# A change to a kernel

A Trainium2 kernel in raw Bass. Each change is traced through the code before it is run; then its result is given, and at the end why.

## The inputs

The reference program's inputs, by name, type and shape:

~~~text
x: float32 [8, 512, 1024]
ctx_2048: float32 [8, 512, 1024]
g_xattn: float32 [1]
g_ffn: float32 [1]
L0_xattn_ssm_kernel: float32 [64, 1024]
L0_xattn_D: float32 [64]
L0_ffn_G: float32 [1024, 8]
L0_ffn_gate_w: float32 [8, 128, 1024]
L0_ffn_up_w: float32 [8, 128, 1024]
L0_ffn_down_w: float32 [8, 1024, 128]
L0_ffn_lora_A: float32 [8, 16, 1024]
L0_ffn_lora_B: float32 [8, 1024, 16]
~~~

## The kernel

This version passes the check below. Parts that the changes do not touch are left out, as marked.

~~~python
from contextlib import ExitStack
import concourse.bass as bass
from concourse import mybir
F32 = mybir.dt.float32
F32R = mybir.dt.float32r
ALU = mybir.AluOpType
ACT = mybir.ActivationFunctionType
AX = mybir.AxisListType
P = 128
B, CH, L = 8, 512, 1024
HD = 8
NH = CH // HD
HT = 2
CT = HT * HD
NT = CH // CT
NC = L // P
IB = HD * B
WR = IB + IB // 2
ND = 4
YC = ND * IB + IB // 2
# ... lines 21 to 24 left out
KW = L + P
KS = KW - 3 * P
TW, SW = 6 * P, 5 * P
NP = NC // 2
ORDER = (1, 2, 3, 0)
EPS = 1e-5
HALF = 512
E, F, R = 8, 128, 16
# ... lines 33 to 46 left out
def keep_busy(nc, out, weights, moving, count):
    for _ in range(count):
        nc.tensor.matmul(out, weights, moving, start=True, stop=True)
def view(ap, dims, shift=0):
    return bass.AP(tensor=ap.tensor, offset=ap.offset + shift, ap=[list(ap.ap[0])] + [list(d) for d in dims])
class Constants:
    def __init__(self, nc, ctx, g_xattn, g_ffn, ident, order, utri, ones, iota, grid, number):
# ... lines 54 to 60 left out
        self.first = [(self.ident, ident), (self.g_xattn, g_xattn)]
        self.later = [(self.g_ffn, g_ffn), (self.order, order), (self.utri, utri), (self.ones, ones), (self.iota, iota),
                      (self.grid, grid), (self.number, number)]
def attend(nc, logits, constants, x_d, c_d, k_d, dskip_d, ag_d, w_d, khi_d, klo_d, kshi_d, kslo_d, out_d, normed_d, whi_d, wlo_d):
    ctx = ExitStack()
    with ctx:
        sb = lambda n, s, dt=F32: ctx.enter_context(nc.sbuf_tensor(n, s, dt))
        sem = lambda n: ctx.enter_context(nc.semaphore(n))
# ... lines 69 to 71 left out
        cT = [sb(f"cT{p}", [P, HT, NC, WR]) for p in range(2)]
        qT = [sb(f"qT{p}", [P, HT, NC, WR]) for p in range(2)]
        kv = sb("kv", [P, NC, YC])
        kvhi = [sb(f"kvhi{h}", [P, NC, YC], F32R) for h in range(HT)]
        kvlo = [sb(f"kvlo{h}", [P, NC, YC], F32R) for h in range(HT)]
        diff = sb("diff", [P, 2, YC])
        diff_hi = [sb(f"diff_hi{h}", [P, 2, YC], F32R) for h in range(HT)]
        diff_lo = [sb(f"diff_lo{h}", [P, 2, YC], F32R) for h in range(HT)]
        t_hi = [sb(f"t_hi{h}", [P, TW], F32R) for h in range(HT)]
        t_lo = [sb(f"t_lo{h}", [P, TW], F32R) for h in range(HT)]
        u_hi = [sb(f"u_hi{h}", [P, SW], F32R) for h in range(HT)]
        common = [sb(f"common{h}", [P, 2, YC]) for h in range(HT)]
        u_lo = [sb(f"u_lo{h}", [P, SW], F32R) for h in range(HT)]
# ... lines 85 to 87 left out
        krow = z[0][0:NH].rearrange("p a c -> p (a c)")[:, 0:KW]
        ksum = z[1][0:NH].rearrange("p a c -> p (a c)")[:, 0:KS]
        flat_hi = kvhi[1][0:NH].rearrange("p c y -> p (c y)")
        flat_lo = kvlo[1][0:NH].rearrange("p c y -> p (c y)")
        krow_hi, ksum_hi = flat_hi[:, 0:KW], flat_hi[:, KW:KW + KS]
        krow_lo, ksum_lo = flat_lo[:, 0:KW], flat_lo[:, KW:KW + KS]
        n2 = [sb(f"n2{p}", [P, L]) for p in range(2)]
        n2_parts = sb("n2_parts", [P, NC, 2, P], F32R)
        ag = sb("ag", [P, NC, E])
        gated = sb("gated", [P, 2 * P])
        ag_parts = sb("ag_parts", [P, NC, 2, E], F32R)
# ... lines 99 to 101 left out
        epsc = sb("epsc", [P, 1])
        sum1 = sb("sum1", [P, 1])
        square1 = sb("square1", [P, 1])
        sd = sb("sd", [P, 1])
# ... lines 106 to 108 left out
        sum2 = sb("sum2", [P, 1])
        square2 = sb("square2", [P, 1])
        sd2 = sb("sd2", [P, 1])
        rs2 = sb("rs2", [P, 1])
        nb2 = sb("nb2", [P, 1])
        low2 = sb("low2", [P, 1])
        Y = [ctx.enter_context(nc.psum_tensor(f"Y{s}", [P, 2, HALF], F32)) for s in range(2)]
        OP = ctx.enter_context(nc.psum_tensor("OP", [P, L], F32))
        XP = ctx.enter_context(nc.psum_tensor("XP", [P, L], F32))
        shared_y = view(OP[:], [[HALF, 2], [1, YC]])
        later_in = sem("later_in")
        const_in = sem("const_in")
        k_in = sem("k_in")
# ... lines 122 to 128 stand in the diff
        c_in = [sem(f"c_in{p}") for p in range(2)]
        t_in = [sem(f"t_in{h}") for h in range(HT)]
        kv_done = sem("kv_done")
        kvhi_done = sem("kvhi_done")
        kvlo_done = [sem(f"kvlo_done{h}") for h in range(HT)]
        square_done = sem("square_done")
        diff_done, diffhi_done = sem("diff_done"), sem("diffhi_done")
        difflo_done = [sem(f"difflo_done{h}") for h in range(HT)]
        shared_ready, common_done = sem("shared_ready"), sem("common_done")
        joined = sem("joined")
        y_ready = sem("y_ready")
        z_done = sem("z_done")
        z_zero = sem("z_zero")
# ... lines 142 to 154 left out
        o_ready = sem("o_ready")
        res_done = sem("res_done")
        x_out = [sem(f"x_out{p}") for p in range(2)]
        st_done = sem("st_done")
        sd_done = sem("sd_done")
        xn_done = sem("xn_done")
        xt_ready = sem("xt_ready")
        q_done = sem("q_done")
        def kernel_window(d, n, row, width):
            return bass.AP(tensor=d.tensor, offset=n * row, ap=[[1, P], [1, width]])
        stored = [lambda i: 8 * i, lambda i: 8 * i - 8]
        with nc.Block() as block:
            @block.sync
# ... lines 168 to 195 stand in the diff
                def body(i, p, first=False, last=False):
                    if not first and not last:
                        eng.wait_ge(kv_done, 4 * i)
                        eng.dma_start(cT[1 - p][:], c_d[i + 1]).then_inc(c_in[1 - p], 16)
                    if not first:
                        eng.wait_ge(res_done, i)
                    if not last:
                        eng.dma_start(x_nat[1 - p][:], x_d[i + 1]).then_inc(x_in[1 - p], 16)
                    if not first:
                        eng.dma_start(out_d[i - 1], x_new[1 - p][:]).then_inc(x_out[1 - p], 16)
                    if not last:
                        eng.wait_ge(y_ready, 8 * i + 4)
                        windows(2 * i + 2, 0)
                    if not first:
                        eng.wait_ge(n2_done, i)
                        eng.dma_start(normed_d[i - 1, :, 0:L], n2[1 - p][:]).then_inc(n2_out[1 - p], 16)
                    eng.wait_ge(wlo_done, i + 1)
                    if not last:
                        eng.dma_start(w_raw[:], w_d[i + 1]).then_inc(w_in, 16)
                    eng.dma_start(whi_d[i], w_hi[:].bitcast(F32)).then_inc(w_out, 16)
                    eng.dma_start(wlo_d[i], w_lo[:].bitcast(F32)).then_inc(w_out, 16)
                    if not last:
                        eng.wait_ge(y_ready, 8 * i + 8)
                        windows(2 * i + 3, 1)
                body(0, 0, first=True)
                body(1, 1)
                with eng.Fori(1, NT // 2 - 1) as k:
                    for p in range(2):
                        body(2 * k + p, p)
                body(NT - 2, 0)
                body(NT - 1, 1, last=True)
                eng.wait_ge(res_done, NT)
                eng.dma_start(out_d[NT - 1], x_new[1][:]).then_inc(x_out[1], 16)
                eng.wait_ge(n2_done, NT)
                eng.dma_start(normed_d[NT - 1, :, 0:L], n2[1][:]).then_inc(n2_out[1], 16)
                for p in range(2):
                    eng.wait_ge(x_out[p], 16 * (NT // 2))
                    eng.wait_ge(n2_out[p], 16 * (NT // 2))
                eng.wait_ge(w_out, 32 * NT)
                eng.wait_ge(later_in, 16 * len(constants.later))
            @block.gpsimd
# ... lines 237 to 243 stand in the diff
                        eng.wait_ge(diff_done, n)
                    c0 = half * (NC // 2)
                    cc = cT[p][:, h, c0:c0 + NC // 2, 0:IB]
                    o = kv[:, c0:c0 + NC // 2, 0:IB]
                    nc.gpsimd.tensor_tensor(view(o, [[YC, NC // 2], [IB, ND - 1], [1, IB]], IB),
                                            view(cc, [[WR, NC // 2], [0, ND - 1], [1, IB]]),
                                            view(cc, [[WR, NC // 2], [B, ND - 1], [1, IB]], B), ALU.mult)
                    nc.gpsimd.tensor_tensor(kv[:, c0:c0 + NC // 2, FULL:YC],
                                            cT[p][:, h, c0:c0 + NC // 2, 0:IB // 2],
# ... lines 253 to 268 stand in the diff
                                            ALU.subtract).then_inc(difflo_done[h], 1)
                def low_w(i):
                    eng.wait_ge(whi_done, i + 1)
                    nc.gpsimd.tensor_tensor(w_lo[:], w_raw[:], w_hi[:].bitcast(F32), ALU.subtract).then_inc(wlo_done, 1)
                def head(i, p, h, have):
                    products(i, h, 0, p, have)
# ... lines 275 to 284 stand in the diff
                    if not last:
                        head(i + 1, 1 - p, 0, 16 * (k + 1 + p))
                body(0, 0, 0)
                body(1, 1, 0)
                with eng.Fori(1, NT // 2 - 1) as k:
                    for p in range(2):
                        body(2 * k + p, p, k)
                body(NT - 2, 0, NT // 2 - 1)
                body(NT - 1, 1, NT // 2 - 1, last=True)
# ... lines 294 to 300 stand in the diff
                                             ACT.Square).then_inc(square_done, 1)
                def high_kv(n, h, half):
                    eng.wait_ge(kv_done, 2 * n + half + 1)
                    eng.wait_ge(square_done, 2 * n + half + 1)
# ... lines 305 to 311 stand in the diff
                def high_difference(n, h):
                    eng.wait_ge(diff_done, n + 1)
                    if not (isinstance(n, int) and n < HT):
                        eng.wait_ge(shared_ready, n - 1)
                    nc.scalar.copy(diff_hi[h][:], diff[:]).then_inc(diffhi_done, 1)
                def head(n, p, h):
                    squares(n, p, h)
                    high_kv(n, h, 0)
                    high_kv(n, h, 1)
                    high_difference(n, h)
                def take_common(n, h):
                    eng.wait_ge(shared_ready, n + 1)
# ... lines 324 to 335 stand in the diff
                    nc.scalar.activation(xn[:], x_nat[p][:], ACT.Square, bias=low[:, 0:1], accum_out=square1[:]).then_inc(sd_done, 1)
                    eng.wait_ge(sd_done, 5 * i + 3)
                    nc.scalar.activation(sd[:], square1[:], ACT.Sqrt, bias=epsc[:, 0:1], scale=1.0 / L).then_inc(sd_done, 1)
                def normalize(i, p):
                    eng.wait_ge(st_done, i + 1)
                    nc.scalar.activation(nb[:], low[:], ACT.Identity, scale=rs[:, 0:1]).then_inc(sd_done, 1)
                    eng.wait_ge(sd_done, 5 * i + 5)
                    nc.scalar.activation(xn[:], x_nat[p][:], ACT.Identity, bias=nb[:, 0:1], scale=rs[:, 0:1]).then_inc(xn_done, 1)
                def normalize2(i, p):
                    eng.wait_ge(n2st_done, i + 1)
                    nc.scalar.activation(nb2[:], low2[:], ACT.Identity, scale=rs2[:, 0:1]).then_inc(n2sd_done, 1)
                    eng.wait_ge(n2sd_done, 4 * i + 4)
                    nc.scalar.activation(n2[p][:], x_new[p][:], ACT.Identity, bias=nb2[:, 0:1], scale=rs2[:, 0:1]).then_inc(n2_done, 1)
                def take_q(i, p):
                    eng.wait_ge(xt_ready, i + 1)
                    if not (isinstance(i, int) and i < 2):
                        eng.wait_ge(z_done, 8 * (i - 1))
                    src = XP[:]
                    nc.scalar.copy(qT[p][:, :, :, 0:IB], view(src, [[IB, HT], [P, NC], [1, IB]]))
                    nc.scalar.copy(qT[p][:, :, :, IB:WR], view(src, [[IB, HT], [P, NC], [1, IB // 2]])) \
                        .then_inc(q_done, 1)
                def high_w(i):
                    eng.wait_ge(w_in, 16 * i + 16)
                    if not (isinstance(i, int) and i < 1):
                        eng.wait_ge(w_out, 32 * i)
                    nc.scalar.copy(w_hi[:], w_raw[:]).then_inc(whi_done, 1)
                def root2(i, p):
                    eng.wait_ge(res_done, i + 1)
                    nc.scalar.mul(low2[:], sum2[:], -1.0 / L).then_inc(n2sd_done, 1)
                    if not (isinstance(i, int) and i < 2):
# ... lines 366 to 369 left out
                                         accum_out=square2[:]).then_inc(n2sd_done, 1)
                    eng.wait_ge(n2sd_done, 4 * i + 2)
                    nc.scalar.activation(sd2[:], square2[:], ACT.Sqrt, bias=epsc[:, 0:1], scale=1.0 / L).then_inc(n2sd_done, 1)
                def high_n2(i):
                    eng.wait_ge(n2t_ready, i + 1)
                    if not (isinstance(i, int) and i < 1):
                        eng.wait_ge(ag_ready, i)
                    nc.scalar.copy(n2_parts[:, :, 0, :], XP[:].rearrange("p (c n) -> p c n", c=NC)).then_inc(n2hi_done, 1)
                def take_small(i):
                    eng.wait_ge(ag_ready, i + 1)
                    if isinstance(i, int) and i < 1:
                        eng.wait_ge(gated_zero, 1)
# ... lines 382 to 398 stand in the diff
                    if not first:
                        root2(i - 1, 1 - p)
                    high_w(i)
                    if not first:
                        normalize2(i - 1, 1 - p)
                    if not (isinstance(i, int) and i < 2):
                        take_small(i - 2)
                    if not last:
                        root(i + 1, 1 - p, 16 * (k + 1 + p))
                    take_common(2 * i + 1, 1)
                    if not last:
                        head(2 * i + 2, 1 - p, 0)
                    if not first:
                        high_n2(i - 1)
                    if not last:
                        normalize(i + 1, 1 - p)
                        take_q(i + 1, 1 - p)
                body(0, 0, 0, first=True)
                body(1, 1, 0)
                with eng.Fori(1, NT // 2 - 1) as k:
                    for p in range(2):
                        body(2 * k + p, p, k)
                body(NT - 2, 0, NT // 2 - 1)
                body(NT - 1, 1, NT // 2 - 1, last=True)
# ... lines 423 to 428 left out
            def _(eng):
                def multiply(i, p, h, n):
# ... lines 431 to 435 left out
                    if not (isinstance(i, int) and i == 0 and h == 0 and n < 2):
                        eng.wait_ge(sum_done, idx - 1)
                    y = Y[s][:, :, 0:YC]
                    if n in (1, 2):
                        eng.wait_ge(common_done, 2 * i + h + 1)
                        nc.vector.tensor_tensor(y, y, common[h][:], (ALU.add, ALU.subtract)[n - 1]).then_inc(joined, 1)
# ... lines 442 to 454 left out
                def total(i, p, h, n):
                    s, r = n % 2, ORDER[n]
                    eng.wait_ge(z_done, 8 * i + 4 * h + n + 1)
                    if h == 0 and n == 0 and not (isinstance(i, int) and i < 2):
# ... lines 459 to 462 left out
                def invert(i):
                    eng.wait_ge(sd_done, 5 * i + 4)
                    nc.vector.reciprocal(rs[:], sd[:]).then_inc(st_done, 1)
                def residual(i, p):
                    eng.wait_ge(o_ready, i + 1)
                    if not (isinstance(i, int) and i < 2):
                        eng.wait_ge(x_out[p], stored[p](i))
                    if not (isinstance(i, int) and i < 1):
                        eng.wait_ge(n2sd_done, 4 * i - 3)
                    nc.vector.scalar_tensor_tensor(out=x_new[p][:], in0=OP[:], scalar=gt[:, 0:1],
                                                   in1=x_nat[p][:], op0=ALU.mult,
                                                   op1=ALU.add, accum_out=sum2[:]).then_inc(res_done, 1)
                def invert2(i):
                    eng.wait_ge(n2sd_done, 4 * i + 3)
                    nc.vector.reciprocal(rs2[:], sd2[:]).then_inc(n2st_done, 1)
                def low_n2(i):
                    eng.wait_ge(n2hi_done, i + 1)
                    nc.vector.tensor_tensor(n2_parts[:, :, 1, :], XP[:].rearrange("p (c n) -> p c n", c=NC), n2_parts[:, :, 0, :].bitcast(F32),
                                            ALU.subtract).then_inc(n2lo_done, 1)
                def take_lr(i):
                    eng.wait_ge(turned, i + 1)
                    at = slice(i, i + 1) if isinstance(i, int) else bass.ds(i, 1)
# ... lines 485 to 491 stand in the diff
                eng.wait_ge(khi_done, 1)
                nc.vector.tensor_tensor(krow_lo, krow, krow_hi.bitcast(F32), ALU.subtract).then_inc(klo_done, 1)
                eng.wait_ge(kshi_done, 1)
                nc.vector.tensor_tensor(ksum_lo, ksum, ksum_hi.bitcast(F32), ALU.subtract).then_inc(kslo_done, 1)
                eng.wait_ge(klo_done, 1)
                eng.wait_ge(kslo_done, 1)
                nc.vector.memset(z[0][:], 0.0)
# ... lines 499 to 507 stand in the diff
                    multiply(i, p, 0, 0)
                    total(i, p, 0, 0)
                    if not first:
                        residual(i - 1, 1 - p)
                    multiply(i, p, 0, 1)
                    total(i, p, 0, 1)
                    if not first:
                        invert2(i - 1)
                    multiply(i, p, 0, 2)
                    total(i, p, 0, 2)
                    multiply(i, p, 0, 3)
                    total(i, p, 0, 3)
                    if not (isinstance(i, int) and i < 2):
                        take_lr(i - 2)
                    if not last:
                        invert(i + 1)
                    multiply(i, p, 1, 0)
                    total(i, p, 1, 0)
                    if not first:
                        low_n2(i - 1)
                    multiply(i, p, 1, 1)
                    total(i, p, 1, 1)
                    multiply(i, p, 1, 2)
# ... lines 531 to 536 stand in the diff
                        body(2 * k + p, p, k)
                body(NT - 2, 0, NT // 2 - 1)
                body(NT - 1, 1, NT // 2 - 1, last=True)
                total(NT - 1, 1, 1, 3)
                residual(NT - 1, 1)
                take_lr(NT - 2)
                invert2(NT - 1)
                low_n2(NT - 1)
                take_lr(NT - 1)
            @block.tensor
            def _(eng):
                def block(out, w_hi, w_lo, d, m_hi, m_lo, c, start=False, stop=False):
                    w = slice(d * P, (d + 1) * P)
# ... lines 550 to 552 left out
                def shared(i, h):
                    eng.wait_ge(t_in[h], 64 * i + 64)
                    eng.wait_ge(difflo_done[h], i + 1)
                    if not (isinstance(i, int) and i == 0 and h == 0):
                        eng.wait_ge(common_done, 2 * i + h)
                    if h == 1 and not (isinstance(i, int) and i < 1):
                        eng.wait_ge(res_done, i)
                    for a in range(2):
                        for c in range(2):
                            mm = block(OP[:, a * HALF:a * HALF + YC], t_hi[h], t_lo[h], 4 + a - c, diff_hi[h], diff_lo[h], c,
                                       start=c == 0, stop=c == 1)
                    mm.then_inc(shared_ready, 1)
                def plain(out, h, d, s, start):
                    return block(out, t_hi[h], t_lo[h], d, kvhi[h], kvlo[h], s, start=start, stop=d == 0)
                def summed(out, h, d, s, start):
                    return block(out, u_hi[h], u_lo[h], d - 1, kvhi[h], kvlo[h], s, start=start)
                def conv(i, h, n):
                    idx = 8 * i + 4 * h + n
                    if n < 2:
                        eng.wait_ge(kvlo_done[h], 2 * i + n + 1)
                    if not (isinstance(i, int) and i == 0 and h == 0 and n < 2):
                        eng.wait_ge(z_done, idx - 1)
                    for a in range(2):
                        out = Y[n % 2][:, a, 0:YC]
                        c = 2 * ORDER[n] + a
                        if n == 1:
                            summed(out, h, 2 + a, 2, start=True)
                            summed(out, h, 1 + a, 3, start=False)
                        if n == 2:
                            summed(out, h, 4 + a, 0, start=True)
                            summed(out, h, 3 + a, 1, start=False)
                        for s in range(0 if n in (0, 3) else NC // 2, c + 1):
                            mm = plain(out, h, c - s, s, start=s == 0)
                    mm.then_inc(y_ready, 1)
                def transpose_x(i):
                    eng.wait_ge(xn_done, i + 1)
                    if not (isinstance(i, int) and i < 1):
                        eng.wait_ge(q_done, i)
                    if not (isinstance(i, int) and i < 2):
                        eng.wait_ge(n2lo_done, i - 1)
                    for c in range(NC):
                        mm = nc.tensor.transpose(XP[:, c * P:(c + 1) * P], xn[:, c * P:(c + 1) * P], ident[:])
                    mm.then_inc(xt_ready, 1)
                def transpose_o(i, p):
                    eng.wait_ge(sum_done, 8 * i + 8)
                    eng.wait_ge(common_done, min(2 * i + 3, 2 * NT) if isinstance(i, int) else 2 * i + 3)
# ... lines 599 to 601 left out
                def transpose_n2(i, p):
                    eng.wait_ge(n2_done, i + 1)
                    if isinstance(i, int) and i < 1:
# ... lines 605 to 607 left out
                    for c in range(NC):
                        mm = nc.tensor.transpose(XP[:, c * P:(c + 1) * P], n2[p][:, c * P:(c + 1) * P], ident[:])
                    mm.then_inc(n2t_ready, 1)
                def project(i):
                    eng.wait_ge(n2lo_done, i + 1)
                    eng.wait_ge(q_done, min(i + 3, NT) if isinstance(i, int) else i + 3)
                    for c in range(NC):
                        mm = nc.tensor.matmul(XP[0:2 * E, 0:2 * P], ag_parts[:, c].rearrange("p o n -> p (o n)"),
                                              n2_parts[:, c].rearrange("p o n -> p (o n)"), start=c == 0, stop=c == NC - 1)
                    mm.then_inc(ag_ready, 1)
                def turn(i):
                    eng.wait_ge(small_done, i + 1)
                    for half in range(2):
# ... lines 621 to 631 stand in the diff
                    conv(i, 0, 2)
                    if not (isinstance(i, int) and i < 2):
                        project(i - 2)
                    conv(i, 0, 3)
                    shared(i, 1)
                    if not (isinstance(i, int) and i < 2):
                        turn(i - 2)
                    conv(i, 1, 0)
                    if not first:
                        transpose_n2(i - 1, 1 - p)
                    conv(i, 1, 1)
                    conv(i, 1, 2)
                    if not last:
# ... lines 645 to 652 stand in the diff
                body(NT - 2, 0)
                body(NT - 1, 1, last=True)
                eng.wait_ge(z_done, 8 * NT - 1)
                def idle(count):
                    keep_busy(nc, Y[0][:, 0, 0:2 * P], t_hi[0][:, 0:P], kvhi[0][:, 0, 0:2 * P], count)
                idle(40)
                transpose_o(NT - 1, 1)
                project(NT - 2)
                turn(NT - 2)
                idle(30)
                transpose_n2(NT - 1, 1)
                idle(20)
                project(NT - 1)
# ... lines 666 to 698 left out
    def load(self, eng, whi_d, wlo_d, e, singly=False):
# ... lines 700 to 712 left out
        eng.indirect_dma_start(out=self.buffer[k % NB][:], out_offset=None, in_=normed_d,
                               in_offset=bass.IndirectOffsetOnAxis(ap=keep.token[:, k:k + 1], axis=0)) \
            .then_inc(self.landed[k % NB], 16)
def route_tokens(nc, ctx, keep, weights, rows, logits, constants, normed_d, whi_d, wlo_d, bhi_d, blo_d, weight_d, spare_d):
    sb = lambda n, s, dt=F32: ctx.enter_context(nc.sbuf_tensor(n, s, dt))
    sem = lambda n: ctx.enter_context(nc.semaphore(n))
# ... lines 719 to 757 left out
    def route_vector(eng):
# ... lines 759 to 775 left out
        link(V.tensor_tensor(sc[:], lg, tokens(col[:]), ALU.subtract), "logits")
# ... lines 777 to 817 left out
        for c in range(2):
# ... lines 819 to 821 left out
            for half in range(2):
                part = slice(half * NT // 2, (half + 1) * NT // 2)
                step(V.tensor_tensor(is_row[:, c, part],
                                     row_f[:, c, part].rearrange("p (t o) -> p t o", o=1).to_broadcast([P, NT // 2, P]),
                                     iota[:].rearrange("p (o n) -> p o n", o=1).to_broadcast([P, NT // 2, P]),
                                     ALU.is_equal), "row%d%d" % (c, half))
# ... lines 828 to 875 left out
    def route_gpsimd(eng):
# ... lines 877 to 880 left out
        for c in range(2):
            eng.wait_ge(rt, at["slot%d" % c])
            for half in range(2):
                part = slice(half * NT // 2, (half + 1) * NT // 2)
# ... lines 885 to 895 left out
    def route_tensor(eng):
        def idle(count):
            keep_busy(nc, UNUSED[:, 0:2 * P], ones_r, keep.sums[:], count)
# ... lines 899 to 912 left out
        for c in range(2):
            for half in range(2):
                idle(((105, 16), (36, 16))[c][half])
                eng.wait_ge(num_done, 2 * c + half + 1)
                eng.wait_ge(rt, at["row%d%d" % (c, half)])
                for t in range(half * NT // 2, (half + 1) * NT // 2):
# ... lines 919 to 923 left out
def experts_on_slots(nc, ctx, keep, constants, weights, rows, whi_d, wlo_d, bhi_d, blo_d, normed_d, rows_d):
    sb = lambda n, s, dt=F32: ctx.enter_context(nc.sbuf_tensor(n, s, dt))
    sem = lambda n: ctx.enter_context(nc.semaphore(n))
# ... lines 927 to 981 left out
    def slots_scalar(eng):
        def high(k, p):
            eng.wait_ge(xt_ready, k + 1)
            if not (isinstance(k, int) and k < 2):
                eng.wait_ge(gu_ready, k - 1)
            nc.scalar.copy(xt_hi[p][:], XT[:].rearrange("p (c n) -> p c n", c=NC)).then_inc(xhi_done, 1)
        def slot(k, q, first=False, last=False):
# ... lines 989 to 992 left out
            if not (isinstance(k, int) and k < 2):
# ... lines 994 to 997 left out
            if not first:
# ... lines 999 to 1001 left out
        def copy_out(k, q):
            eng.wait_ge(d_ready, k + 1)
            eng.wait_ge(wrow_done, k + 1)
            if not (isinstance(k, int) and k < NB):
# ... lines 1006 to 1009 left out
        slot(0, 0, first=True)
# ... lines 1011 to 1018 left out
    def slots_vector(eng):
        def row_weight(k, q):
            eng.wait_ge(xr_in[q], 4 * (k - q) + 16)
            if not (isinstance(k, int) and k < NB):
# ... lines 1023 to 1025 left out
            at = slice(k, k + 1) if isinstance(k, int) else bass.ds(k, 1)
# ... lines 1027 to 1029 left out
        def lows(k, p):
            eng.wait_ge(xhi_done, k + 1)
            nc.vector.tensor_tensor(xt_lo[p][:], XT[:].rearrange("p (c n) -> p c n", c=NC),
                                    xt_hi[p][:].bitcast(F32), ALU.subtract).then_inc(xlo_done, 1)
        def copy_out(k, q):
            eng.wait_ge(d_ready, k + 1)
            eng.wait_ge(wrow_done, k + 1)
            if not (isinstance(k, int) and k < NB):
                eng.wait_ge(scattered[q], 4 * (k - q) + 16)
            nc.vector.tensor_scalar(made[q][:, HALF:L], D[1][:], wrow[q][:, 0:1], None, ALU.mult).then_inc(d_out[1], 1)
        def slot(k, q, first=False, last=False):
# ... lines 1041 to 1046 left out
            if not first:
                copy_out(k - 1, (q - 1) % NB)
            eng.wait_ge(hhi_done, k + 1)
            nc.vector.tensor_tensor(ht_lo[p][:], GU[p][:, 0:P], ht_hi[p][:, 0:P].bitcast(F32), ALU.subtract)
            nc.vector.tensor_tensor(ht_hi[p][ST:2 * ST, P:2 * P], GU[p][ST:2 * ST, P:2 * P],
                                    ht_hi[p][ST:2 * ST, P:2 * P].bitcast(F32), ALU.subtract).then_inc(hlo_done, 1)
# ... lines 1053 to 1056 left out
        slot(0, 0, first=True)
# ... lines 1058 to 1065 left out
    def slots_tensor(eng):
        def transposes(k, q):
            eng.wait_ge(xr_in[q], 4 * (k - q) + 16)
            if not (isinstance(k, int) and k < 1):
# ... lines 1070 to 1073 left out
        def first_product(k, p, odd):
            eng.wait_ge(xlo_done, k + 1)
            if not (isinstance(k, int) and k < 2):
# ... lines 1077 to 1087 left out
        def second_product(k, p, odd):
            eng.wait_ge(hlo_done, k + 1)
            if not (isinstance(k, int) and k < 1):
# ... lines 1091 to 1103 left out
        def turn(k, p):
            eng.wait_ge(h_done, k + 1)
            eng.wait_ge(lr_done, k + 1)
            if not (isinstance(k, int) and k < 1):
# ... lines 1108 to 1119 left out
        def slot(k, q, first=False, last=False):
# ... lines 1121 to 1128 left out
            if not first:
# ... lines 1130 to 1136 left out
        slot(0, 0, first=True)
# ... lines 1138 to 1146 left out
def build(nc, x, c, k, dskip, g1, g2, ident, ag, w, order, utri, ones, iota, grid, number, out):
    dram = lambda n, s: nc.dram_tensor(n, s, F32).ap()
    khi, klo = dram("khi", [NH, KW]), dram("klo", [NH, KW])
    kshi, kslo = dram("kshi", [NH, KS]), dram("kslo", [NH, KS])
# ... lines 1151 to 1153 left out
    with ExitStack() as ctx:
        logits = ctx.enter_context(nc.sbuf_tensor("logits", [P, NT, E], F32))
        constants = Constants(nc, ctx, g1, g2, ident, order, utri, ones, iota, grid, number)
        attend(nc, logits, constants, x, c, k, dskip, ag, w, khi, klo, kshi, kslo, out, normed, whi, wlo)
# ... lines 1158 to 1185 left out
def kernel(**inputs):
# ... lines 1187 to 1194 left out
    c = a["ctx_2048"].reshape(B, NT, HT, HD, NC, P).transpose(1, 5, 2, 4, 3, 0)[:, ::-1].reshape(NT, P, HT, NC, IB)
    k = a["L0_xattn_ssm_kernel"]
    b = a["L0_ffn_lora_B"].transpose(0, 2, 1).reshape(E, R, P // R, NT // E, BQ).transpose(0, 3, 1, 2, 4).reshape(NT, P, BQ)
    arrays = {
# ... lines 1199 to 1205 left out
        "ag": np.ascontiguousarray(a["L0_ffn_G"].reshape(NC, P, E).transpose(1, 0, 2)),
# ... lines 1207 to 1224 left out
~~~

## The check

Each version is built for the chip and then run in the instruction-level simulator with its race detector on. The run must end, and the outputs must be finite and agree with the reference within bounds. A version can fail by a data race, a semaphore race, a deadlock, NaN or inf, wrong values, a read of memory that it has not written, or a refusal by the build. The simulator fills memory that was never written with NaN and refuses most reads of bytes that still belong to an earlier tile.

## Change 1, to the kernel above

~~~diff
--- before.py
+++ after.py
@@ -122,7 +122,9 @@
         k_sum = sem("k_sum")
         khi_done, klo_done = sem("khi_done"), sem("klo_done")
         ks_sum, kshi_done, kslo_done = sem("ks_sum"), sem("kshi_done"), sem("kslo_done")
-        k_out = sem("k_out")
+        k_out = [sem(f"k_out{n}") for n in range(4)]
+        eps_ready = sem("eps_ready")
+        c_first, ag_in, root_ready = sem("c_first"), sem("ag_in"), sem("root_ready")
         ag_split = sem("ag_split")
         gate_ready = sem("gate_ready")
         x_in = [sem(f"x_in{p}") for p in range(2)]
@@ -168,28 +170,43 @@
             def _(eng):
                 eng.dma_start(krow, k_d).then_inc(k_in, 16)
                 eng.dma_start(dcol[:], dskip_d).then_inc(k_in, 16)
+                eng.dma_start(cT[0][:, 0], c_d[0][:, 0]).then_inc(c_first, 16)
                 eng.dma_start(x_nat[0][:], x_d[0]).then_inc(x_in[0], 16)
-                eng.dma_start(cT[0][:], c_d[0]).then_inc(c_in[0], 16)
                 for s, d in constants.first:
                     eng.dma_start(s[:], d).then_inc(const_in, 16)
-                eng.dma_start(ag[:], ag_d).then_inc(const_in, 16)
+                eng.wait_ge(khi_done, 1)
+                eng.dma_start(khi_d, krow_hi.bitcast(F32)).then_inc(k_out[0], 16)
+                eng.wait_ge(klo_done, 1)
+                eng.dma_start(klo_d, krow_lo.bitcast(F32)).then_inc(k_out[1], 16)
+                eng.wait_ge(kshi_done, 1)
+                eng.dma_start(kshi_d, ksum_hi.bitcast(F32)).then_inc(k_out[2], 16)
+                eng.wait_ge(kslo_done, 1)
+                eng.dma_start(kslo_d, ksum_lo.bitcast(F32)).then_inc(k_out[3], 16)
+                def window_hi(n, h):
+                    eng.dma_start(t_hi[h][:].bitcast(F32), kernel_window(khi_d, n, KW, TW)).then_inc(t_in[h], 16)
+                def window_lo(n, h):
+                    eng.dma_start(t_lo[h][:].bitcast(F32), kernel_window(klo_d, n, KW, TW)).then_inc(t_in[h], 16)
+                def sum_window_hi(n, h):
+                    eng.dma_start(u_hi[h][:].bitcast(F32), kernel_window(kshi_d, n, KS, SW)).then_inc(t_in[h], 16)
+                def sum_window_lo(n, h):
+                    eng.dma_start(u_lo[h][:].bitcast(F32), kernel_window(kslo_d, n, KS, SW)).then_inc(t_in[h], 16)
+                def windows(n, h):
+                    window_hi(n, h)
+                    window_lo(n, h)
+                    sum_window_hi(n, h)
+                    sum_window_lo(n, h)
+                eng.wait_ge(k_out[0], 16)
+                window_hi(0, 0)
+                eng.wait_ge(k_out[1], 16)
+                window_lo(0, 0)
+                eng.wait_ge(k_out[2], 16)
+                sum_window_hi(0, 0)
+                eng.wait_ge(k_out[3], 16)
+                sum_window_lo(0, 0)
+                eng.dma_start(cT[0][:, 1], c_d[0][:, 1]).then_inc(c_in[0], 16)
+                windows(1, 1)
+                eng.dma_start(ag[:], ag_d).then_inc(ag_in, 16)
                 eng.dma_start(w_raw[:], w_d[0]).then_inc(w_in, 16)
-                eng.wait_ge(khi_done, 1)
-                eng.dma_start(khi_d, krow_hi.bitcast(F32)).then_inc(k_out, 16)
-                eng.wait_ge(klo_done, 1)
-                eng.dma_start(klo_d, krow_lo.bitcast(F32)).then_inc(k_out, 16)
-                eng.wait_ge(kshi_done, 1)
-                eng.dma_start(kshi_d, ksum_hi.bitcast(F32)).then_inc(k_out, 16)
-                eng.wait_ge(kslo_done, 1)
-                eng.dma_start(kslo_d, ksum_lo.bitcast(F32)).then_inc(k_out, 16)
-                eng.wait_ge(k_out, 64)
-                def windows(n, h):
-                    eng.dma_start(t_hi[h][:].bitcast(F32), kernel_window(khi_d, n, KW, TW)).then_inc(t_in[h], 16)
-                    eng.dma_start(t_lo[h][:].bitcast(F32), kernel_window(klo_d, n, KW, TW)).then_inc(t_in[h], 16)
-                    eng.dma_start(u_hi[h][:].bitcast(F32), kernel_window(kshi_d, n, KS, SW)).then_inc(t_in[h], 16)
-                    eng.dma_start(u_lo[h][:].bitcast(F32), kernel_window(kslo_d, n, KS, SW)).then_inc(t_in[h], 16)
-                for h in range(HT):
-                    windows(h, h)
                 eng.dma_start(cT[1][:], c_d[1]).then_inc(c_in[1], 16)
                 for s, d in constants.later:
                     eng.dma_start(s[:], d).then_inc(later_in, 16)
@@ -237,7 +254,10 @@
             def _(eng):
                 def products(i, h, half, p, have):
                     n = 2 * i + h
-                    eng.wait_ge(c_in[p], have)
+                    if have is None:
+                        eng.wait_ge(c_first, 16)
+                    else:
+                        eng.wait_ge(c_in[p], have)
                     if not (isinstance(n, int) and n < 1):
                         eng.wait_ge(kvhi_done, 2 * n - 2 + half + 1)
                         eng.wait_ge(kvlo_done[1 - h], 2 * i - 2 * (1 - h) + half + 1)
@@ -253,16 +273,20 @@
                                             cT[p][:, h, c0:c0 + NC // 2, IB // 2:IB], ALU.mult).then_inc(kv_done, 1)
                 def difference(n):
                     eng.wait_ge(square_done, 2 * n + 1)
-                    if not (isinstance(n, int) and n < 1):
+                    if isinstance(n, int) and n < 1:
+                        eng.wait_ge(kv_done, 1)
+                    else:
                         eng.wait_ge(diffhi_done, n)
                     nc.gpsimd.tensor_tensor(diff[:], kv[:, 0:2, :], kv[:, 2:4, :], ALU.subtract).then_inc(diff_done, 1)
+                def low_half(n, h, half):
+                    eng.wait_ge(kvhi_done, 2 * n + half + 1)
+                    c0 = half * (NC // 2)
+                    nc.gpsimd.tensor_tensor(kvlo[h][:, c0:c0 + NC // 2, :], kv[:, c0:c0 + NC // 2, :],
+                                            kvhi[h][:, c0:c0 + NC // 2, :].bitcast(F32),
+                                            ALU.subtract).then_inc(kvlo_done[h], 1)
                 def low_kv(n, h):
-                    for half in range(2):
-                        eng.wait_ge(kvhi_done, 2 * n + half + 1)
-                        c0 = half * (NC // 2)
-                        nc.gpsimd.tensor_tensor(kvlo[h][:, c0:c0 + NC // 2, :], kv[:, c0:c0 + NC // 2, :],
-                                                kvhi[h][:, c0:c0 + NC // 2, :].bitcast(F32),
-                                                ALU.subtract).then_inc(kvlo_done[h], 1)
+                    low_half(n, h, 0)
+                    low_half(n, h, 1)
                 def low_difference(n, h):
                     eng.wait_ge(diffhi_done, n + 1)
                     nc.gpsimd.tensor_tensor(diff_lo[h][:], diff[:], diff_hi[h][:].bitcast(F32),
@@ -275,10 +299,16 @@
                     products(i, h, 1, p, have)
                     difference(2 * i + h)
                     if isinstance(i, int) and i == 0 and h == 1:
-                        eng.wait_ge(k_out, 64)
+                        for done in k_out:
+                            eng.wait_ge(done, 16)
                     low_kv(2 * i + h, h)
                     low_difference(2 * i + h, h)
-                head(0, 0, 0, 16)
+                products(0, 0, 0, 0, None)
+                difference(0)
+                low_half(0, 0, 0)
+                low_difference(0, 0)
+                products(0, 0, 1, 0, None)
+                low_half(0, 0, 1)
                 def body(i, p, k, last=False):
                     head(i, p, 1, 16 * (k + 1))
                     low_w(i)
@@ -294,7 +324,10 @@
             @block.scalar
             def _(eng):
                 def squares(n, p, h):
-                    eng.wait_ge(kv_done, 2 * n + 1)
+                    if isinstance(n, int) and n < 1:
+                        eng.wait_ge(c_first, 16)
+                    else:
+                        eng.wait_ge(kv_done, 2 * n + 1)
                     for half in range(2):
                         c0 = half * (NC // 2)
                         nc.scalar.activation(kv[:, c0:c0 + NC // 2, 0:IB], cT[p][:, h, c0:c0 + NC // 2, 0:IB],
@@ -305,7 +338,8 @@
                     if half == 0 and not (isinstance(n, int) and n < HT):
                         eng.wait_ge(y_ready, NP * (n - 1))
                     if isinstance(n, int) and n == 1:
-                        eng.wait_ge(k_out, 64)
+                        for done in k_out:
+                            eng.wait_ge(done, 16)
                     c0 = half * (NC // 2)
                     nc.scalar.copy(kvhi[h][:, c0:c0 + NC // 2, :],
                                    kv[:, c0:c0 + NC // 2, :]).then_inc(kvhi_done, 1)
@@ -324,12 +358,16 @@
                     if not (isinstance(n, int) and n < HT):
                         eng.wait_ge(joined, 2 * n - 2)
                     nc.scalar.copy(common[h][:], shared_y).then_inc(common_done, 1)
-                def root(i, p, have):
+                def sum_x(i, p, have):
                     eng.wait_ge(x_in[p], have)
                     if not (isinstance(i, int) and i < 1):
                         eng.wait_ge(xt_ready, i)
                         eng.wait_ge(st_done, i)
                     nc.scalar.activation(xn[:], x_nat[p][:], ACT.Identity, accum_out=sum1[:]).then_inc(sd_done, 1)
+                def root(i, p, have):
+                    sum_x(i, p, have)
+                    square_x(i, p)
+                def square_x(i, p):
                     eng.wait_ge(sd_done, 5 * i + 1)
                     nc.scalar.mul(low[:], sum1[:], -1.0 / L).then_inc(sd_done, 1)
                     eng.wait_ge(sd_done, 5 * i + 2)
@@ -382,17 +420,25 @@
                     else:
                         eng.wait_ge(turned, i)
                     nc.scalar.copy(gated[0:2 * E, :], XP[0:2 * E, 0:2 * P]).then_inc(small_done, 1)
+                eng.wait_ge(eps_ready, 1)
+                nc.scalar.activation(sd[:], epsc[:], ACT.Sqrt).then_inc(root_ready, 1)
                 eng.wait_ge(k_sum, 1)
                 nc.scalar.copy(krow_hi, krow).then_inc(khi_done, 1)
                 eng.wait_ge(ks_sum, 1)
                 nc.scalar.copy(ksum_hi, ksum).then_inc(kshi_done, 1)
-                eng.wait_ge(const_in, 48)
+                squares(0, 0, 0)
+                high_kv(0, 0, 0)
+                sum_x(0, 0, 16)
+                high_difference(0, 0)
+                eng.wait_ge(root_ready, 1)
+                square_x(0, 0)
+                normalize(0, 0)
+                high_kv(0, 0, 1)
+                eng.wait_ge(const_in, 32)
                 nc.scalar.activation(gt[:], gate[:], ACT.Tanh).then_inc(gate_ready, 1)
+                take_q(0, 0)
+                eng.wait_ge(ag_in, 16)
                 nc.scalar.copy(ag_parts[:, :, 0, :], ag[:]).then_inc(ag_split, 1)
-                root(0, 0, 16)
-                normalize(0, 0)
-                head(0, 0, 0)
-                take_q(0, 0)
                 def body(i, p, k, first=False, last=False):
                     take_common(2 * i, 0)
                     head(2 * i + 1, p, 1)
@@ -485,7 +531,7 @@
                     to = logits[:, at, :].rearrange("p o n -> p (o n)")
                     nc.vector.tensor_reduce(to, view(XP[:], [[1, E], [P, 2], [E, 2]], HALF), AX.XY, ALU.add).then_inc(lr_done, 1)
                 nc.vector.memset(gated[:], 0.0).then_inc(gated_zero, 1)
-                nc.vector.memset(epsc[:], EPS)
+                nc.vector.memset(epsc[:], EPS).then_inc(eps_ready, 1)
                 eng.wait_ge(k_in, 32)
                 nc.vector.tensor_tensor(krow[:, P - 1:P], krow[:, P - 1:P], dcol[:], ALU.add).then_inc(k_sum, 1)
                 nc.vector.tensor_tensor(ksum, krow[:, P:P + KS], krow[:, 3 * P:3 * P + KS], ALU.add).then_inc(ks_sum, 1)
@@ -499,9 +545,6 @@
                 nc.vector.memset(z[1][:], 0.0).then_inc(z_zero, 1)
                 eng.wait_ge(z_zero, 1)
                 invert(0)
-                eng.wait_ge(gate_ready, 1)
-                eng.wait_ge(ag_split, 1)
-                nc.vector.tensor_tensor(ag_parts[:, :, 1, :], ag[:], ag_parts[:, :, 0, :].bitcast(F32), ALU.subtract).then_inc(ag_split, 1)
                 def body(i, p, k, first=False, last=False):
                     if not first:
                         total(i - 1, 1 - p, 1, 3)
@@ -531,6 +574,9 @@
                     total(i, p, 1, 2)
                     multiply(i, p, 1, 3)
                 body(0, 0, 0, first=True)
+                eng.wait_ge(gate_ready, 1)
+                eng.wait_ge(ag_split, 1)
+                nc.vector.tensor_tensor(ag_parts[:, :, 1, :], ag[:], ag_parts[:, :, 0, :].bitcast(F32), ALU.subtract).then_inc(ag_split, 1)
                 body(1, 1, 0)
                 with eng.Fori(1, NT // 2 - 1) as k:
                     for p in range(2):
@@ -621,11 +667,18 @@
                         mm = nc.tensor.transpose(XP[:, HALF + half * P:HALF + (half + 1) * P],
                                                  gated[:, half * P:(half + 1) * P], ident[:])
                     mm.then_inc(turned, 1)
-                eng.wait_ge(const_in, 48)
-                transpose_x(0)
+                eng.wait_ge(eps_ready, 1)
+                keep_busy(nc, Y[1][:, 0, 0:2 * P], gated[:, 0:P], gated[:], 20)
+                eng.wait_ge(const_in, 32)
                 def body(i, p, first=False, last=False):
-                    shared(i, 0)
-                    conv(i, 0, 0)
+                    if first:
+                        eng.wait_ge(t_in[0], 64)
+                        conv(0, 0, 0)
+                        transpose_x(0)
+                        shared(0, 0)
+                    else:
+                        shared(i, 0)
+                        conv(i, 0, 0)
                     if not first:
                         transpose_o(i - 1, 1 - p)
                     conv(i, 0, 1)
@@ -645,8 +698,8 @@
                         transpose_x(i + 1)
                     conv(i, 1, 3)
                 body(0, 0, first=True)
+                body(1, 1)
                 eng.wait_ge(ag_split, 2)
-                body(1, 1)
                 with eng.Fori(1, NT // 2 - 1) as k:
                     for p in range(2):
                         body(2 * k + p, p)
~~~

### Trace

1. Hunks in order.
   - Semaphores: `k_out` becomes four; `eps_ready`, `c_first`, `ag_in`, `root_ready` are new.
   - Sync: `cT[0]` is loaded in two parts (`c_first`, `c_in[0]`), each window follows its own `k_out[n]`, and `ag` moves to `ag_in`.
   - GpSimd: `products` gets a `None` form, `difference(0)` waits on `kv_done`, `low_kv` splits, and the first head is reordered.
   - Scalar: `squares(0)` waits on `c_first`, `root` splits, an early Sqrt writes `sd`, and the prologue is reordered.
   - Vector: `eps_ready` is raised; the low part of `ag_parts` moves after body 0.
   - Tensor: 20 matmuls run on `gated` into `Y[1]`; `transpose_x(0)` moves behind `conv(0,0,0)`; the `ag_split` wait moves behind `body(1, 1)`.

2. `cT[0]`. Before, one 16 on `c_in[0]` covered both halves. Now `cT[0][:, 0]` gives `c_first` 16 and `cT[0][:, 1]` gives `c_in[0]` 16. Readers of index 0 at n=0 are `products(0, 0, half, 0, None)` and `squares(0, 0, 0)`, both behind `wait_ge(c_first, 16)`. Readers of index 1 are `head(0, 0, 1, 16*(0+1))`, which waits for 16, and `squares(1)`, behind `kv_done` 3, raised by products after that wait. The load of `c_d[2]` brings `c_in[0]` to 32, and body(1) asks `16 * (0+1+1)` = 32. Counts hold.

3. Can `c_d[2]` overwrite `cT[0]` under `squares(1)`? Sync body 1 waits only `kv_done` 4, but body 0 ends on `wait_ge(y_ready, 8)`. That needs `conv(0,1,*)`, thus `kvlo_done[1]`, `kvhi_done` and the squares. Ordered.

4. Kernel windows. `window_hi(0, 0)` reads `khi_d` after `k_out[0]` reaches 16, its only increment; the other three pair likewise. `windows(1, 1)` comes after all four waits. The DMA page requires a wait on the full count before a dependent DMA, and these are such waits with one DMA per semaphore. `t_in[0]` collects 4×16 = 64 and is waited on only at the full 64.

5. Aliases: `krow_hi` and `ksum_hi` lie in `kvhi[1]`, the low parts in `kvlo[1]`. The first overwrites are `high_kv(1, 1, ...)` and `low_kv(1, 1)`; each loops `for done in k_out: eng.wait_ge(done, 16)` first. `high_kv(0, 0, ...)` touches `kvhi[0]` only. The memsets of `z` follow `klo_done` and `kslo_done`, which follow the scalar copies.

6. GpSimd first head. `difference(0)` reads `kv[:, 0:2]` and `kv[:, 2:4]`, chunks 0-3, all half 0 since NC//2 = 4. Columns 0:IB come from Scalar (`square_done` 1), IB:YC from Pool itself, and the new `wait_ge(kv_done, 1)` meets the skill's warning that Pool instructions do not by themselves order the cores. `low_half(0,0,0)` waits `kvhi_done` 1, itself behind `kv_done` 1. `low_difference` waits `diffhi_done` 1. `low_half(0,0,1)` waits `kvhi_done` 2, behind `kv_done` 2 and `square_done` 2.

7. Question: may `squares(1)` overwrite half 1 of `kv` while `low_half(0,0,1)` reads it? `squares(1)` waits `kv_done` 3, carried by the second multiply of `products(0,1,0)`, which Pool takes after `low_half(0,0,1)`. Each core processes its own 16 partitions in queue order, and both instructions split the partitions identically, so completion on all cores implies the read ended. Products of half 1 additionally wait `kvlo_done[0]` 2. The removed buffer instruction (`low_difference` used to stand between) changes no order.

8. `squares(0)` without `kv_done`: it writes columns 0:IB, products write IB:YC; bytes are disjoint and nothing earlier owned `kv`.

9. Scalar prologue. `epsc` is read after `eps_ready`. The early Sqrt writes `sd`; the real one follows `wait_ge(root_ready, 1)`. Counts for i=0: `sum_x` 1, `low` 2, square 3, sqrt 4, `nb` 5, matching the waits 5i+1, +2, +3, `invert` 5i+4 and `normalize` 5i+5. The early Sqrt raises `root_ready`, not `sd_done`, so nothing shifts. `const_in` 32 equals two entries in `constants.first`; `ag` has `ag_in` 16 before `ag_parts` is written. Both visible `const_in` waits changed to 32; waits in omitted lines cannot be read.

10. Cycle search. Scalar: `high_kv(0,0,0)` needs `kv_done` 1 from Pool, which needs only DMA. `high_difference` needs `difference(0)`, which needs square 1 and `kv_done` 1. Pool then blocks on `diffhi_done` 1, released there, and runs products of half 1. Scalar `normalize` needs `st_done` 1 from `invert(0)`, reached by Vector after `khi_done` and `kshi_done`, already raised. `high_kv(0,0,1)` needs `kv_done` 2, available. `take_q(0,0)` needs `xt_ready`: Tensor must first finish `conv(0,0,0)`, needing `t_in[0]` 64 and `kvlo_done[0]` 1. Neither needs `take_q`. Sync reaches the windows without waiting on Tensor. No cycle.

11. `conv(0,0,0)`: ORDER[0] = 1, c = 2 and 3, s runs up to 3, so only half 0 of `kvhi[0]`/`kvlo[0]` is read; `kvlo_done[0]` ≥ 1 suffices. The added `t_in[0]` wait replaces the one `shared` used to supply. `shared(0, 0)` still waits `difflo_done[0]` 1 itself. `conv(0,0,1)` asks `kvlo_done[0]` 2, raised by the last prologue line on Pool.

12. Busy matmuls: operands are `gated[:, 0:P]` (128×128) and `gated[:]` (128×256), fp32, out 256 fp32 columns = 1 KiB in one bank. The writer is `memset(gated[:], 0.0)`, issued just before the `epsc` memset that raises `eps_ready`; the skill calls VectorE's queue strict FIFO and says a held-back next op starts after the pipe drains, so is the earlier memset certainly complete? VectorE instructions flow through one in-order pipe, and the later completion follows the earlier writes. The preceding version read `epsc` through later increments in just that manner. Zeros times zeros stay finite.

13. Later touch of those bytes: `gated` is rewritten by `take_small(0)` behind `ag_ready` 1, from a Tensor instruction far later. `Y[1]` is next written by `conv(0,0,1)` on the same engine with `start=True`, in order; Vector reads it only after that (its `y_ready` wait lies in omitted lines). No two engines meet in the bank.

14. Moved `ag` work. `gt` is first used in `residual(0)` inside body(1), after the moved `gate_ready` wait. On Tensor, `ag_parts` is first read by `project(0)` in body(2); Tensor's `wait_ge(ag_split, 2)` stands before the loop. Vector raises the second increment between its bodies 0 and 1, needing `ag_split` 1 from Scalar's prologue. Tensor's body 1 does not depend on `ag_parts`, so no wait closes a loop.

15. `transpose_x(0)` needs `ident`: `const_in` 32 is waited before body 0. Its XP output is taken by `take_q(0,0)`, and `transpose_x(1)` waits `q_done` 1.

16. Seven more semaphores; the total is partly hidden, and the visible names are far below 256.

17. Weighing: every moved read keeps a writer and a wait. The riskiest new access is Tensor's read of `gated`, closed by `eng.wait_ge(eps_ready, 1)` behind the in-order memsets; next is `squares(1)` over half 1 of `kv`, closed by `kv_done` 3 in Pool order. The forecast is that this version passes.

Verdict before the run: it passes the check (chance of passing: 84 in 100).

### Result

The version passed the check. It also gave the right result on a Trainium2 chip.

## Why change 1 passed

A near version failed with a data race:

~~~text
RaceCondition: Single-core race (core 0)
READ(kv) without proper synchronization with prior op WRITE(kv) which is Pool instruction #6, but this READ is only synchronized with Pool instructions through #4.
Prior Instruction I-327 :  PL TensorTensor wait:S[c_first]>=16 out=[dt.float32@kv_set+64:[[2304, 128], [288, 4], [1, 192]]] in=[dt.float32@cT0_set:[[1536, 128], [96, 4], [0, 3], [1, 64]], dt.float32@cT0_set+8:[[1536, 128], [96, 4], [8, 3], [1, 64]]] op=AluOpType.mult 
[cut]
~~~

From that version to this one:

~~~diff
--- before.py
+++ after.py
@@ -274,5 +274,7 @@
                 def difference(n):
                     eng.wait_ge(square_done, 2 * n + 1)
-                    if not (isinstance(n, int) and n < 1):
+                    if isinstance(n, int) and n < 1:
+                        eng.wait_ge(kv_done, 1)
+                    else:
                         eng.wait_ge(diffhi_done, n)
                     nc.gpsimd.tensor_tensor(diff[:], kv[:, 0:2, :], kv[:, 2:4, :], ALU.subtract).then_inc(diff_done, 1)
@@ -697,6 +699,6 @@
                     conv(i, 1, 3)
                 body(0, 0, first=True)
+                body(1, 1)
                 eng.wait_ge(ag_split, 2)
-                body(1, 1)
                 with eng.Fori(1, NT // 2 - 1) as k:
                     for p in range(2):
~~~

The easiest place to break was `difference(0)`. In the passing kernel, `squares` waited on `kv_done` 2n+1. So `wait_ge(square_done, 2 * n + 1)` also proved that the half-0 products were in `kv`. Change 1 starts `squares(0)` on `c_first` alone, so that indirect proof is gone for n = 0. For n ≥ 1 `squares` still waits on `kv_done`.

`difference(0)` reads `kv[:, 0:2, :]` and `kv[:, 2:4, :]`. Columns IB:YC, that is 64 to 288, come from Pool, and `eng.wait_ge(kv_done, 1)` now orders them. That increment sits on the second multiply of `products(0, 0, 0, 0, None)`, after the first.

The near version lacked this wait. Its message names the write as I-327, a Pool multiply waiting on `S[c_first]>=16`. Its output is `kv_set+64`, four blocks of 288 with 192 columns: the first multiply of half 0. The reader is cut off. The other readers of half 0 of `kv`, `high_kv` and `low_half`, wait on `kv_done` or on `kvhi_done`, which follows it, and the repair adds a wait on the writer only in `difference(0)`, so the reader is the subtract there. The repair's other hunk moves Tensor's `wait_ge(ag_split, 2)` and does not touch `kv`.

The rule comes from the message: a read counts as ordered only by synchronization that reaches the writing instruction, even when both run on Pool. Here that reached only #4, and the write is #6. This version also gave the right result on the chip; no chip run of the near version is shown.

The trace in hindsight. Step 6 decided it: it names Pool as writer of IB:YC and closes the read with `wait_ge(kv_done, 1)`. It does not say that the change itself removed the older protection, the `kv_done` wait in `squares(0)`.

Step 6 is false where it says the wait "meets the skill's warning". That warning concerns partitions which a different core wrote. `kv` and `diff` all start at partition 0 here, so each core reads its own 16. The message's rule decides instead.

Step 17 ranked the `gated` read as riskiest; the near run points to `difference(0)`. Step 12 rests partly on the preceding version. The result shows the checker accepts `eps_ready` as covering the `gated` memset. Left-out lines stayed unread in steps 9 and 13.

To carry over. When a wait is loosened on one engine, as `squares(0)` went from `kv_done` to `c_first`, list every instruction that relied on that engine's semaphore as indirect proof of the old wait, including readers on the original writer's own Pool queue, and check that each now waits directly or on a semaphore that still follows the writer's, as `low_half` does on `kvhi_done`.
